# A change to a kernel

A Trainium2 kernel in raw Bass. Each change is traced through the code before it is run; then its result is given, and at the end why.

## The inputs

From the reference program:

~~~python
kernel_name = 'mk_xattn_ffn_d1_seqx_r8_1ece05'
~~~

The reference program's inputs, by name, type and shape:

~~~text
x: float32 [16, 256, 128]
ctx_768: float32 [16, 64, 96]
L0_xattn_Wq: float32 [128, 128]
L0_xattn_bq: float32 [128]
L0_xattn_Wk: float32 [96, 128]
L0_xattn_bk: float32 [128]
L0_xattn_Wv: float32 [96, 128]
L0_xattn_bv: float32 [128]
L0_xattn_Wo: float32 [128, 128]
L0_xattn_bo: float32 [128]
L0_ffn_gate_w: float32 [64, 128]
L0_ffn_gate_bias: float32 [64]
L0_ffn_eg_w: float32 [64, 64, 128]
L0_ffn_eu_w: float32 [64, 64, 128]
L0_ffn_ed_w: float32 [64, 128, 64]
L0_ffn_sg_w: float32 [128, 128]
L0_ffn_su_w: float32 [128, 128]
L0_ffn_sd_w: float32 [128, 128]
~~~

## The kernel

This version passes the check below. Parts that the changes do not touch are left out, as marked.

~~~python
from contextlib import ExitStack
import numpy as np
import concourse.bass as bass
from concourse import mybir
F32 = mybir.dt.float32
BF16 = mybir.dt.bfloat16
I32 = mybir.dt.int32
U32 = mybir.dt.uint32
ALU = mybir.AluOpType
ACT = mybir.ActivationFunctionType
AX = mybir.AxisListType
P = 128
B = 16
TPB = 2
TOK = TPB * P
KV = 64
D = 128
DC = 96
NH = 16
DH = D // NH
HP = NH // 2
VW = 2 * (DH + 1)
E = 64
INTER = 64
G = 8
TG = 4
TOPK = 6
QUAD = 4
SLOTS = 4
PAGES = E + B * TOK * TOPK // P
NQ = PAGES // QUAD
CODE, EXPERT, WEIGHT = D, D + 1, D + 2
PC = D + 3
FILL = B * TOK * TOPK // P // B
FIRST_FILL = PAGES % FILL
FILLS = PAGES // FILL
FILLS_AHEAD = 1 + (E - FIRST_FILL) // FILL + 1
NO_CODE = 1000000
SCALE = 1.0 / float(np.sqrt(DH))
EPS = 1e-5
BIG = 3.0e38
TAKEN = -1.0e38
ROUTE_STEPS = 20
PLACE_STEPS = 21
NCONST = 9
MADE = 12
def build(nc, x, ctx_rows, wq, bq, wk, bk, wv, bv, wo, bo, gate_w, gate_bias, eg, eu, ed, sg, su, sd, out, pages, results):
    with ExitStack() as ctx:
        def sb(name, shape, dt=F32):
            return ctx.enter_context(nc.sbuf_tensor(name, shape, dt))
        def ps(name, cols):
            return ctx.enter_context(nc.psum_tensor(name, [P, cols], F32))
        def sem(name):
            return ctx.enter_context(nc.semaphore(name))
# ... lines 55 to 69 left out
        before = sb("before", [P, P])
# ... lines 71 to 201 left out
        def line(ap):
            return ap.rearrange("(a n) -> a n", a=1)
        def col(ap):
            return ap.rearrange("(p a) -> p a", a=1)
        def stages(b):
            if not isinstance(b, int):
                return True, True, True, True, True, True
            return 0 <= b + 2 < B, b + 1 < B, 0 <= b < B, 1 <= b <= B, 2 <= b <= B + 1, 3 <= b
        def phase1(body):
            for b in range(-1, 4):
                body(b, b % 2)
            return range(4, B - 4, 2), range(B - 4, B + 3)
# ... lines 214 to 216 left out
            def load_ctx(b):
                for half in range(2):
                    sp.dma_start(ctx_s[half * KV:(half + 1) * KV, :], ctx_rows[bass.ds(b, 1), :, :].rearrange(
                        "a s d -> (a s) d")).then_inc(ctx_in, 16)
            def load_raw(w):
                sp.dma_start(raw_w[:, 0:2, :], eg_v[bass.ds(w, 1), :, :, :].rearrange(
                    "a p j h -> (a p) j h")).then_inc(raw_in, 16)
                sp.dma_start(raw_w[:, 2:4, :], eu_v[bass.ds(w, 1), :, :, :].rearrange(
                    "a p j h -> (a p) j h")).then_inc(raw_in, 16)
                sp.dma_start(raw_w[:, 4:6, :].rearrange("p j (e i) -> p (j e) i", e=2), ed_v[
                    bass.ds(w, 1), :, :, :].rearrange("a h e i -> (a h) e i")).then_inc(raw_in, 16)
            def prefill(k):
                sp.wait_ge(prefilled, 16 * (k + 1))
                sp.dma_start(fill_v[bass.ds(k, 1), :, :].rearrange("k p c -> (k p) c"),
                             empty[:, :, :].rearrange("p r c -> p (r c)")).then_inc(prefilled, 16)
            def load_batch(b):
                sp.wait_ge(xt_done, b + 1)
                load_ctx(b + 1)
                sp.wait_ge(wd_done, b + 1)
                load_raw(b)
# ... lines 237 to 247 left out
            sp.wait_ge(empty_ready, 1)
            sp.dma_start(pages[0:FIRST_FILL * P, :].rearrange("(p r) c -> p (r c)", p=P),
                         empty[:, 0:FIRST_FILL, :].rearrange("p r c -> p (r c)")).then_inc(prefilled, 16)
            for b in range(4):
                load_batch(b)
                prefill(2 * b)
                prefill(2 * b + 1)
            with sp.Fori(4, B - 1) as b:
                load_batch(b)
                prefill(b + 4)
            sp.wait_ge(wd_done, B)
            load_raw(B - 1)
            prefill(FILLS - 2)
            prefill(FILLS - 1)
            for t in range(TPB):
                sp.wait_ge(scattered[t], 16 * TOPK * B)
            def load_quads(i, first):
                for j in range(SLOTS):
                    q = i * SLOTS + j
                    if not first:
                        sp.wait_ge(code_ready, q - SLOTS + 1)
                    sp.dma_start(pg[j][:, :, :], quad_v[bass.ds(q, 1), :, :, :].rearrange(
                        "a p g c -> (a p) g c")).then_inc(page_in[j], 16)
            load_quads(0, True)
            with sp.Fori(1, NQ // SLOTS) as i:
                load_quads(i, False)
            for j in range(SLOTS):
                sp.wait_ge(y_out[j], 16 * QUAD * NQ // SLOTS)
            sp.wait_ge(gu_done, NQ)
            def load_results(i, first):
                for j in range(SLOTS):
                    n = i * SLOTS + j
                    if not first:
                        sp.wait_ge(summed, n - SLOTS + 1)
                    sp.dma_start(ys[j], ys_v[:, bass.ds(n * 2, 2), :, :]).then_inc(ys_in[j], 16)
            load_results(0, True)
            with sp.Fori(1, B // SLOTS) as i:
                load_results(i, False)
            sp.wait_ge(out_done, 16 * B)
        @block.gpsimd
        def _(pool):
            pool.memset(ident[:, :], 0.0).then_inc(zeroed, 1)
            pool.memset(before[:, :], 1.0).then_inc(zeroed, 1)
            pool.memset(head_mask[:, :], 1.0).then_inc(zeroed, 1)
            pool.memset(zeros[:, :], 0.0).then_inc(made, 1)
            pool.memset(eps_s[:, :], EPS).then_inc(made, 1)
            pool.memset(minus_half[:, :], -0.5).then_inc(made, 1)
            pool.memset(grp[:, :, G:], BIG).then_inc(made, 1)
            pool.memset(msk[:, :, E:], BIG).then_inc(made, 1)
            pool.wait_ge(zeroed, 3)
            pool.affine_select(out=ident[:, :], in_=ident[:, :], compare_op=ALU.not_equal, fill=1.0, base=0,
                               pattern=[[-1, P]], channel_multiplier=1).then_inc(made, 1)
            pool.affine_select(out=before[:, :], in_=before[:, :], compare_op=ALU.is_ge, fill=0.0, base=-1,
                               pattern=[[1, P]], channel_multiplier=-1).then_inc(made, 1)
            pool.affine_select(out=head_mask[:, :], in_=head_mask[:, :], compare_op=ALU.is_ge, fill=0.0, base=0,
                               pattern=[[-DH, NH]], channel_multiplier=1).then_inc(halved, 1)
            pool.wait_ge(halved, 1)
            pool.affine_select(out=head_mask[:, :], in_=head_mask[:, :], compare_op=ALU.is_ge, fill=0.0, base=DH - 1,
                               pattern=[[DH, NH]], channel_multiplier=-1).then_inc(made, 1)
            pool.iota(iota_e[:, :], [[1, E]], base=0, channel_multiplier=0,
                      allow_small_or_imprecise_dtypes=True).then_inc(made, 1)
            pool.iota(base2[:, :], [[P, E]], base=2 * P, channel_multiplier=0,
                      allow_small_or_imprecise_dtypes=True).then_inc(made, 1)
            for t in range(TPB):
                pool.iota(payload[t][:, :, CODE].bitcast(I32), [[1, TOPK]], base=t * P * TOPK - TOK * TOPK,
                          channel_multiplier=TOPK).then_inc(made, 1)
            pool.memset(v_all[:, :, :, :], 0.0).then_inc(values_zeroed, 1)
            def inverse_deviations(b, side, first, after):
                part = slice(first, after)
                pool.tensor_tensor(ve[:, part], mv[:, part, 1], eps_s[:, part], ALU.add).then_inc(ve_done, 1)
                pool.wait_ge(ve_done, b + 3)
                pool.tensor_tensor(rstd[side][:, part], ve[:, part], minus_half[:, part], ALU.pow).then_inc(rstd_done, 1)
            def centre(n, dst, part, centred):
                pool.tensor_tensor(dst[:, :, :], xb[:, bass.ds(TPB * n, TPB), :], mv[:, part, 0:1].to_broadcast([P, TPB, D]),
                                   ALU.subtract).then_inc(centred, 1)
            of_x, of_x2 = slice(0, TPB), slice(TPB, 2 * TPB)
            def expand_k(n):
                pool.wait_ge(k_ready, n + 1)
                pool.tensor_tensor(k_exp[:, :, :], k_t[:, :].unsqueeze(1).to_broadcast([P, NH, KV]),
                                   head_mask[:, :].unsqueeze(2).to_broadcast([P, NH, KV]),
                                   ALU.mult).then_inc(kexp_ready, 1)
            def wait_payload(n, t):
                pool.wait_ge(place_ready, TPB * n + t + 1)
                pool.wait_ge(payload_x, TPB * n + t + 1)
                pool.wait_ge(prefilled, 16 * (n + FILLS_AHEAD))
                pool.wait_ge(spared, TPB * n + t)
                pool.tensor_tensor(spare[:, :], zeros[:, 0:1], zeros[:, 0:1], ALU.add).then_inc(spared, 1)
            def scatter(t, ks=range(TOPK)):
                for k in ks:
                    pool.indirect_dma_start(out=pages[:, :], out_offset=bass.IndirectOffsetOnAxis(
                        ap=place_i[t][:, k:k + 1], axis=0), in_=payload[t][:, k, :], in_offset=None,
                        bounds_check=PAGES * P - 1, oob_is_err=False).then_inc(scattered[t], 16)
            def body(b, side):
                s0, s1, s2, so, s3, s4 = stages(b)
                if s3:
                    pool.wait_ge(mv2_done, TPB * (b - 1))
                    if not isinstance(b, int) or b >= 4:
                        pool.wait_ge(payload_x, TPB * (b - 3))
                    centre(b - 2, xn2[side], of_x2, x2c_ready)
                if s0:
                    pool.wait_ge(mv1_done, TPB * (b + 3))
                    pool.wait_ge(xt_done, b + 2)
                if s0 or s3:
                    inverse_deviations(b, side, 0 if s0 else TPB, 2 * TPB if s3 else TPB)
                if s3:
                    pool.wait_ge(rstd_done, b + 3)
                    pool.wait_ge(x2c_ready, b - 1)
                    pool.tensor_tensor(xn2[side][:, :, :], xn2[side][:, :, :],
                                       rstd[side][:, of_x2].unsqueeze(2).to_broadcast([P, TPB, D]), ALU.mult).then_inc(xn2_ready, TPB)
                if s0:
                    centre(b + 2, xn, of_x, xc_ready)
                if s1:
                    expand_k(b + 1)
                if s4:
                    wait_payload(b - 3, 0)
                    scatter(0)
                    wait_payload(b - 3, 1)
                    scatter(1)
            pool.wait_ge(mv1_done, TPB)
            inverse_deviations(-2, 0, 0, TPB)
            centre(0, xn, of_x, xc_ready)
            loop, last = phase1(body)
            with pool.Fori(loop.start, loop.stop, loop.step) as b:
                body(b, 0)
                body(b + 1, 1)
            for b in last:
                body(b, b % 2)
            def quads(i):
                for j in range(SLOTS):
                    q = i * SLOTS + j
                    pool.wait_ge(code_ready, q + 1)
                    pool.wait_ge(y_ready, q + 1)
                    pool.wait_ge(spared, q + TPB * B)
                    pool.tensor_tensor(spare[:, :], zeros[:, 0:1], zeros[:, 0:1], ALU.add).then_inc(spared, 1)
                    for g in range(QUAD):
                        pool.indirect_dma_start(out=results[:, :], out_offset=bass.IndirectOffsetOnAxis(
                            ap=codes[j][:, g:g + 1], axis=0), in_=y_s[j][:, g, :], in_offset=None,
                            bounds_check=B * TOK * TOPK - 1, oob_is_err=False).then_inc(y_out[j], 16)
            with pool.Fori(0, NQ // SLOTS) as i:
                quads(i)
        @block.scalar
        def _(act):
            def copy(dst, src):
                return act.activation(dst, src, ACT.Copy)
            def transposed_x(n):
                act.wait_ge(xt_done, n + 1)
                copy(xn_t[:, :], bank_q[:, 0:TOK]).then_inc(xts_ready, 1)
                copy(ctx_t[:, :], bank_q[0:DC, TOK:TOK + P]).then_inc(xts_ready, 1)
            def evacuate_qk(n):
                act.wait_ge(qkv_done, n + 1)
                act.activation(k_t[:, :], bank_q[:, TOK:TOK + KV], ACT.Identity, bias=bk_s[:, 0:1]).then_inc(k_ready, 1)
                act.activation(q_t[:, :], bank_q[:, 0:TOK], ACT.Identity, bias=bqs_s[:, 0:1], scale=SCALE).then_inc(q_ready, 1)
            def transposed_x2(n):
                act.wait_ge(x2t_done, n + 1)
                copy(x2_t[:, :], bank_r[:, 0:TOK]).then_inc(x2t_ready, 1)
                copy(x_all[:, bass.ds(n * TOK, TOK)], bank_r[:, 0:TOK]).then_inc(x2t_ready, 1)
            def exps(b, j):
                if j == 0:
                    act.wait_ge(shifted, b + 1)
                    act.activation(p_s[:, j, :], p_s[:, j, :], ACT.Exp).then_inc(p_ready, 1)
                else:
                    act.wait_ge(negated, b + 1)
                    for h in range(NH):
                        part = slice(h * KV, (h + 1) * KV)
                        last = act.activation(p_s[:, j, part], bank_s[j][:, part], ACT.Exp, bias=minus_max[:, h:h + 1])
                    last.then_inc(p_ready, 1)
            def copy_pt(b, j):
                act.wait_ge(pt_done, TPB * b + j + 1)
                copy(p_t[:, j, :], bank_s[j][:, :]).then_inc(pt_ready, 1)
            def sigmoid_exp(n):
                act.wait_ge(logit_done, n + 1)
                act.activation(sig[:, :, :].rearrange("p t e -> p (t e)"), bank_r[:, TOK:TOK + TPB * E], ACT.Exp,
                               scale=-1.0).then_inc(sig_ready, 1)
            def scale_x(n, side):
                act.wait_ge(xc_ready, n + 1)
                for t in range(TPB):
                    act.activation(xn[:, t, :], xn[:, t, :], ACT.Identity, scale=rstd[side][:, t:t + 1]).then_inc(xn_ready, 1)
            def copy_ranks(n):
                act.wait_ge(ranks_done, n + 1)
                act.wait_ge(placed, PLACE_STEPS * TPB * n)
                copy(ranks[:, :, :, :].rearrange("p a t e -> p (a t e)"), bank_r[:, 0:TOK]).then_inc(ranks_ready, 1)
            def fill_payload(n, side, t):
                act.wait_ge(xn2_ready, TPB * n + t + 1)
                act.wait_ge(scattered[t], 16 * TOPK * n)
                copy(payload[t][:, :, 0:D], xn2[side][:, t, :].unsqueeze(1).to_broadcast([P, TOPK, D])).then_inc(payload_x, 1)
            def gate_up_weights(w):
                act.wait_ge(wgu_done, w + 2)
                copy(w_gu[:, bass.ds(4 * w, 4), :].rearrange("p e (u i) -> p u e i", u=2),
                     bank_w[:, :].rearrange("p (u e i) -> p u e i", u=2, e=4)).then_inc(wgu_ready, 1)
            def down_weights(w):
                act.wait_ge(wd_done, w + 2)
                for a in range(2):
                    copy(w_d[:, bass.ds(4 * w, 4), :].rearrange("p (j a) h -> p j a h", a=2)[:, :, a, :],
                         bank_w[a * INTER:(a + 1) * INTER, 0:2 * P].rearrange("p (j h) -> p j h", j=2)).then_inc(wd_ready, 1)
            def body(b, side):
                s0, s1, s2, so, s3, s4 = stages(b)
                if s1:
                    transposed_x(b + 1)
                if s4:
                    copy_ranks(b - 3)
                    fill_payload(b - 3, 1 - side, 0)
                if s2:
                    exps(b, 0)
                if s1:
                    evacuate_qk(b + 1)
                if s2:
                    exps(b, 1)
                if s3:
                    transposed_x2(b - 2)
                if so:
                    act.wait_ge(ot_done, b)
                    copy(o_t[:, :], bank_o[:, 0:TOK]).then_inc(ot_ready, 1)
                if s2:
                    copy_pt(b, 0)
                if s3:
                    sigmoid_exp(b - 2)
                if s4:
                    fill_payload(b - 3, 1 - side, 1)
                if s2:
                    copy_pt(b, 1)
                if s0:
                    scale_x(b + 2, side)
                if s2:
                    gate_up_weights(b)
                    down_weights(b)
            act.wait_ge(gwt_done, 1)
            copy(gw_t[:, :], bank_r[:, 0:E]).then_inc(gwt_ready, 1)
            scale_x(0, 0)
            act.wait_ge(dve_made, 2)
            act.wait_ge(const_in, 16 * NCONST)
            act.wait_ge(wgu_done, 1)
            copy(sg_t[:, :], bank_w[:, 0:P]).then_inc(wgu_ready, 1)
            copy(su_t[:, :], bank_w[:, P:2 * P]).then_inc(wgu_ready, 1)
            act.wait_ge(wd_done, 1)
            copy(sd_t[:, :], bank_w[:, 0:P]).then_inc(wd_ready, 2)
            loop, last = phase1(body)
            with act.Fori(loop.start, loop.stop, loop.step) as b:
                body(b, 0)
                body(b + 1, 1)
            for b in last:
                body(b, b % 2)
            def page_x(q, j):
                act.wait_ge(pxt_done, q + 1)
                copy(pxt[j % 2][:, :], xt_ps[j % 2]).then_inc(pxt_ready, 1)
            def page_result(i, j, first):
                act.wait_ge(y_done, i * SLOTS + j + 1)
                if not first:
                    act.wait_ge(y_out[j], 16 * QUAD * i)
                act.wait_ge(code_ready, i * SLOTS + j + 1)
                for g in range(QUAD):
                    scaled = act.activation(y_s[j][:, g, :], bank_o[:, g * D:(g + 1) * D], ACT.Identity,
                                            scale=scales[j][:, g:g + 1])
                scaled.then_inc(y_ready, 1)
            def quads(i, first, last):
                for j in range(SLOTS):
                    q = i * SLOTS + j
                    act.wait_ge(gu_done, q + 1)
                    if not (first and j == 0):
                        act.wait_ge(h_ready, q)
                    act.activation(s_act[:, :, :], gu_ps[j % 2].rearrange("p (g u i) -> p g u i", g=QUAD, u=2)[:, :, 0, :],
                                   ACT.Silu).then_inc(act_ready, 1)
                    if j == 0:
                        act.wait_ge(sh_gate, i + 1)
                        act.activation(sh_act[:, :], bank_r[:, 0:TOK], ACT.Silu).then_inc(sh_silu, 1)
                    if j + 1 < SLOTS:
                        page_x(q + 1, j + 1)
                    elif not last:
                        page_x(q + 1, 0)
                    if j > 0:
                        page_result(i, j - 1, first)
                page_result(i, SLOTS - 1, first)
            act.activation(sh_act[:, 0:1], zeros[:, 0:1], ACT.Silu).then_inc(silu_loaded, 1)
            act.wait_ge(silu_loaded, 1)
            page_x(0, 0)
            quads(0, True, False)
            with act.Fori(1, NQ // SLOTS - 1) as i:
                quads(i, False, False)
            quads(NQ // SLOTS - 1, False, True)
            def store(n):
                act.wait_ge(summed, n + 1)
                act.dma_start(out_v[:, bass.ds(n * TPB, TPB), :], xb[:, bass.ds(n * TPB, TPB), :]).then_inc(out_done, 16)
            with act.Fori(0, B) as n:
                store(n)
        @block.vector
        def _(dve):
            dve.memset(empty[:, :, :], 0.0).then_inc(empty_zeroed, 1)
            dve.wait_ge(empty_zeroed, 1)
            dve.memset(empty[:, :, CODE:CODE + 1].bitcast(I32), NO_CODE).then_inc(empty_ready, 1)
            dve.wait_ge(made, MADE)
            dve.memset(fill[:, :], 0.0)
            dve.memset(ones_h[:, :], 1.0)
            for g in range(QUAD):
                dve.memset(digit[:, g:g + 1], float(E ** g))
            dve.memset(next_page[1][:, :], float(E)).then_inc(dve_made, 1)
            def x_tile(i):
                return xb[:, bass.ds(i, 1), :].rearrange("p t h -> p (t h)")
            def stats(n, t, st, st_done):
                dve.bn_stats(st[:, t, :], x_tile(TPB * n + t)).then_inc(st_done, 1)
            def aggregate(st, mv, mv_done):
                for t in range(TPB):
                    dve.bn_aggr(mv[:, t, :], st[:, t, :]).then_inc(mv_done, 1)
            def maxima(b, j):
                dve.wait_ge(scores_done, TPB * b + j + 1)
                dve.tensor_reduce(mx[:, j, :], bank_s[j][:, :].rearrange("p (h k) -> p h k", k=KV), AX.X,
                                  ALU.max).then_inc(mx_done, 1)
            def shift(b):
                dve.wait_ge(mx_done, TPB * b + 1)
                dve.tensor_tensor(p_s[:, 0, :].rearrange("p (h k) -> p h k", k=KV),
                                  bank_s[0][:, :].rearrange("p (h k) -> p h k", k=KV),
                                  mx[:, 0, :].unsqueeze(2).to_broadcast([P, NH, KV]), ALU.subtract).then_inc(shifted, 1)
            def negate(b):
                dve.wait_ge(mx_done, TPB * (b + 1))
                dve.tensor_scalar(minus_max[:, :], mx[:, 1, :], -1.0, None, ALU.mult).then_inc(negated, 1)
            def routing(n, fillers):
                at = {}
                def chained(name, ins):
                    at[name] = len(at) + 1
                    ins.then_inc(route, 1)
                def after(name):
                    dve.wait_ge(route, n * ROUTE_STEPS + at[name])
                def filler():
                    if fillers:
                        fillers.pop(0)()
                flat = lambda t: t[:, :, :].rearrange("p t e -> p (t e)")
                dve.wait_ge(sig_ready, n + 1)
                chained("one_more", dve.tensor_scalar(flat(sig), flat(sig), 1.0, None, ALU.add))
                filler()
                after("one_more")
                chained("sigmoid", dve.reciprocal(flat(score), flat(sig)))
                filler()
                after("sigmoid")
                chained("score", dve.tensor_tensor(score[:, :, :], score[:, :, :],
                                                   gb_s[:, :].unsqueeze(1).to_broadcast([P, TPB, E]), ALU.add))
                after("score")
                chained("groups", dve.tensor_reduce(grp[:, :, 0:G], score[:, :, :].rearrange("p t (g e) -> p t g e", g=G),
                                                    AX.X, ALU.max))
                after("groups")
                filler()
                for t in range(TPB):
                    chained(("top_groups", t), dve.max(grp_top[:, t, :], grp[:, t, :]))
                filler()
                after(("top_groups", 1))
                filler()
                for t in range(TPB):
                    chained(("kept", t), dve.match_replace(grp_rep[:, t, :], grp_top[:, t, :], grp[:, t, :], -BIG))
                for t in range(TPB):
                    after(("kept", t))
                    chained(("masked", t), dve.scalar_tensor_tensor(
                        out=msk[:, t, 0:E].rearrange("p (g e) -> p g e", g=G),
                        in0=grp_rep[:, t, 0:G].unsqueeze(2).to_broadcast([P, G, E // G]), scalar=TAKEN,
                        in1=score[:, t, :].rearrange("p (g e) -> p g e", g=G), op0=ALU.is_lt, op1=ALU.mult))
                filler()
                after(("masked", 1))
                filler()
                for t in range(TPB):
                    chained(("top", t), dve.max(top[:, t, :], msk[:, t, :]))
                after(("top", 1))
                chained("sum", dve.tensor_reduce(wsum[:, :], top[:, :, 8 - TOPK:8], AX.X, ALU.add))
                for t in range(TPB):
                    chained(("chosen", t), dve.match_replace(msk_rep[:, t, :], top[:, t, :], msk[:, t, :], -BIG))
                    chained(("index", t), dve.max_index(top_at[:, t, :], top[:, t, :], msk[:, t, :]))
                after("sum")
                chained("divisor", dve.tensor_scalar(wsum[:, :], wsum[:, :], 1e-8, None, ALU.add))
                after(("chosen", 1))
                dve.tensor_scalar(chosen[:, :, :], msk_rep[:, :, 0:E], TAKEN, None, ALU.is_lt).then_inc(chosen_ready, 1)
                after("divisor")
                chained("factor", dve.reciprocal(wsum[:, :], wsum[:, :]))
                after("factor")
                chained("weight", dve.tensor_tensor(weight[:, :, :], top[:, :, 8 - TOPK:8],
                                                    wsum[:, :].unsqueeze(2).to_broadcast([P, TPB, TOPK]), ALU.mult))
                assert len(at) == ROUTE_STEPS
            def find_places(n, t, late, between={}):
                at = {}
                base = PLACE_STEPS * (TPB * n + t)
                def chained(name, ins):
                    at[name] = len(at) + 1
                    ins.then_inc(placed, 1)
                    if name in between:
                        between[name]()
                def after(name):
                    dve.wait_ge(placed, base + at[name])
                dve.wait_ge(ranks_ready, n + 1)
                if not (isinstance(n, int) and n == 0 and t == 0):
                    dve.wait_ge(placed, base - TOPK)
                chained("filled_to", dve.tensor_tensor(filled_to[:, :], ranks[:, 1, t, :], fill[:, :], ALU.add))
                chained("rank", dve.tensor_tensor(rank[:, :], ranks[:, 0, t, :], fill[:, :], ALU.add))
                late()
                dve.wait_ge(scattered[t], 16 * TOPK * n)
                chained("expert", dve.tensor_copy(payload[t][:, :, EXPERT].bitcast(U32), top_at[:, t, 8 - TOPK:8]))
                chained("expert_f", dve.tensor_copy(expert_f[t][:, :], top_at[:, t, 8 - TOPK:8]))
                after("filled_to")
                chained("opens", dve.tensor_scalar(opens[:, :], filled_to[:, :], float(P), None, ALU.is_gt))
                chained("weight", dve.tensor_copy(payload[t][:, :, WEIGHT], weight[:, t, :]))
                code = payload[t][:, :, CODE].bitcast(I32)
                chained("code", dve.tensor_scalar(code, code, TOK * TOPK, None, ALU.add))
                after("rank")
                chained("row_here", dve.scalar_tensor_tensor(out=row[:, :], in0=rank[:, :], scalar=-2.0 * P, in1=base2[:, :],
                                                             op0=ALU.add, op1=ALU.add))
                after("opens")
                chained("pages", dve.tensor_tensor_scan(next_page[t][:, :], opens[:, :], zeros[:, :],
                                                        next_page[1 - t][:, E - 1:E], ALU.add, ALU.add))
                chained("fill", dve.scalar_tensor_tensor(out=fill[:, :], in0=opens[:, :], scalar=-float(P),
                                                         in1=filled_to[:, :], op0=ALU.mult, op1=ALU.add))
                after("pages")
                chained("jump", dve.scalar_tensor_tensor(out=jump[:, :], in0=next_page[t][:, :], scalar=float(P),
                                                         in1=base2[:, :], op0=ALU.mult, op1=ALU.subtract))
                after("jump")
                chained("jumped", dve.scalar_tensor_tensor(out=jumped[:, :], in0=rank[:, :], scalar=float(P), in1=jump[:, :],
                                                           op0=ALU.is_ge, op1=ALU.mult))
                chained("move", dve.scalar_tensor_tensor(out=move[:, :], in0=jump[:, :], scalar=float(P), in1=opens[:, :],
                                                         op0=ALU.add, op1=ALU.mult))
                after("jumped")
                chained("row", dve.tensor_tensor(row[:, :], row[:, :], jumped[:, :], ALU.add))
                after("move")
                chained("base2", dve.tensor_tensor(base2[:, :], base2[:, :], move[:, :], ALU.add))
                after("row")
                for k in range(TOPK):
                    chained(("pick", k), dve.scalar_tensor_tensor(
                        out=picked[:, k, :], in0=iota_e[:, :], scalar=expert_f[t][:, k:k + 1], in1=row[:, :],
                        op0=ALU.is_equal, op1=ALU.mult, accum_out=place[t][:, k:k + 1]))
                assert len(at) == PLACE_STEPS
            def places_to_int(n, t):
                dve.wait_ge(placed, PLACE_STEPS * (TPB * n + t + 1))
                dve.tensor_copy(place_i[t][:, :], place[t][:, :]).then_inc(place_ready, 1)
            def v_block(n, h):
                dve.wait_ge(q_ready, n + 1)
                rows = slice(h * KV, (h + 1) * KV)
                dve.tensor_copy(v_all[rows, bass.ds(n, 1), :, h * (DH + 1):h * (DH + 1) + DH].rearrange("p b a d -> p (b a) d"),
                                bank_q[rows, TOK + KV:TOK + KV + D].rearrange("p (a h d) -> p a h d", h=2, d=DH)[
                                    :, :, h, :]).then_inc(vblk_ready, 1)
            pv = bank_o[:, 0:TPB * HP * VW].rearrange("p (h e) -> p h e", e=DH + 1)
            def sum_inverse(b):
                dve.wait_ge(pv_done, b + 1)
                dve.reciprocal(rsum[:, :], pv[:, :, DH]).then_inc(rsum_done, 1)
            def divide_by_sum(b):
                dve.wait_ge(rsum_done, b + 1)
                dve.tensor_tensor(o_s[:, :, :], pv[:, :, 0:DH], rsum[:, :].unsqueeze(2).to_broadcast([P, TPB * NH, DH]),
                                  ALU.mult).then_inc(o_ready, 1)
            def add_attention(b):
                dve.wait_ge(wo_done, b + 1)
                xt = xb[:, bass.ds(TPB * b, TPB), :]
                dve.tensor_tensor(xt, bank_o[:, TOK:2 * TOK].rearrange("p (t h) -> p t h", h=D), xt, ALU.add).then_inc(x2_done, 1)
            def residual_stats(n):
                for t in range(TPB):
                    stats(n, t, st2, st2_done)
            def first_stats(n, t):
                if t == 0:
                    dve.wait_ge(mv1_done, TPB * n)
                stats(n, t, st1, st1_done)
            def body(b, side):
                s0, s1, s2, so, s3, s4 = stages(b)
                if s3:
                    dve.wait_ge(x2_done, b - 1)
                if s2:
                    maxima(b, 0)
                if s3:
                    residual_stats(b - 2)
                    dve.wait_ge(st2_done, TPB * (b - 1))
                    dve.wait_ge(rstd_done, b + 2)
                if s0:
                    dve.wait_ge(st1_done, TPB * (b + 3))
                    dve.wait_ge(xc_ready, b + 2)
                if s2:
                    shift(b)
                    maxima(b, 1)
                if s3:
                    aggregate(st2, mv2, mv2_done)
                if s0:
                    aggregate(st1, mv1, mv1_done)
                if s2:
                    negate(b)
                if s4:
                    find_places(b - 3, 0, lambda: None)
                if so:
                    sum_inverse(b - 1)
                if s4:
                    places_to_int(b - 3, 0)
                if so:
                    divide_by_sum(b - 1)
                if s4:
                    find_places(b - 3, 1, lambda: None)
                nothing = lambda: None
                fillers = [(lambda: places_to_int(b - 3, 1)) if s4 else nothing, (lambda: add_attention(b - 1)) if so else nothing]
                if not isinstance(b, int) or b + 3 < B:
                    fillers += [lambda: first_stats(b + 3, 0), nothing, lambda: first_stats(b + 3, 1)]
                if s1:
                    fillers += [lambda: v_block(b + 1, 0), lambda: v_block(b + 1, 1)]
                if s3:
                    routing(b - 2, fillers)
                for step in fillers:
# ... lines 738 to 762 left out
            def pack_experts(i, j, n):
                dve.wait_ge(page_in[j], 16 * (i + 1))
                if not (isinstance(n, int) and n == 0):
                    dve.wait_ge(packed, n)
                dve.tensor_tensor(digits[:, :], pg[j][0:1, :, EXPERT].bitcast(I32), digit[:, :], ALU.mult).then_inc(digits_done, 1)
                dve.wait_ge(digits_done, n + 1)
                with nc.allow_low_precision(reason="whole numbers below 2 ** 24 are exact in float32"):
                    dve.tensor_reduce(expert_i[j][:, :], digits[:, :], AX.X, ALU.add).then_inc(packed, 1)
# ... lines 771 to 803 left out
            def combine(i, first):
                for j in range(SLOTS):
                    n = i * SLOTS + j
                    dve.wait_ge(ys_in[j], 16 * (i + 1))
                    if not (first and j == 0):
                        dve.wait_ge(summed, n)
                    dve.tensor_reduce(routed[:, :, :], ys[j].rearrange("p t k h -> p t h k"), AX.X, ALU.add).then_inc(added, 1)
                    dve.wait_ge(added, n + 1)
                    xt = xb[:, bass.ds(TPB * n, TPB), :]
                    dve.tensor_tensor(xt, routed[:, :, :], xt, ALU.add).then_inc(summed, 1)
# ... lines 814 to 817 left out
        def _(pe):
            def transposes(outs, ins, done):
                for o, i in zip(outs, ins):
                    k = i.shape[0]
                    last = pe.transpose(o, i, ident[0:k, 0:k])
                last.then_inc(done, 1)
            def mm(dst, w, v):
                return pe.matmul(dst, w, v, start=True, stop=True)
            def transpose_x(n):
                pe.wait_ge(xn_ready, TPB * (n + 1))
                pe.wait_ge(ctx_in, 32 * (n + 1))
                pe.wait_ge(q_ready, n)
                pe.wait_ge(vblk_ready, 2 * n)
                transposes([bank_q[:, t * P:(t + 1) * P] for t in range(TPB)] + [bank_q[0:DC, TOK:TOK + P]],
                           [xn[:, t, :] for t in range(TPB)] + [ctx_s[:, :]], xt_done)
            def project(n):
                pe.wait_ge(xts_ready, 2 * (n + 1))
                mm(bank_q[:, 0:TOK], wq_s[:, :], xn_t[:, :])
                mm(bank_q[:, TOK:TOK + KV], wk_s[:, :], ctx_t[:, 0:KV])
                mm(bank_q[:, TOK + KV:TOK + KV + D], ctx_t[:, :], wv_s[:, :]).then_inc(qkv_done, 1)
            def transpose_x2(n, side):
                pe.wait_ge(xn2_ready, TPB * (n + 1))
                pe.wait_ge(ranks_ready, n)
                transposes([bank_r[:, t * P:(t + 1) * P] for t in range(TPB)], [xn2[side][:, t, :] for t in range(TPB)], x2t_done)
            def logits(n):
                pe.wait_ge(x2t_ready, 2 * (n + 1))
                for t in range(TPB):
                    last = mm(bank_r[:, TOK + t * E:TOK + (t + 1) * E], x2_t[:, t * P:(t + 1) * P], gw_t[:, :])
                last.then_inc(logit_done, 1)
            def count_choosers(n):
                pe.wait_ge(chosen_ready, n + 1)
                m = chosen[:, :, :].rearrange("p t e -> p (t e)")
                mm(bank_r[:, 0:TPB * E], before_h[:, :], m)
                mm(bank_r[:, TPB * E:2 * TPB * E], ones_h[:, :], m).then_inc(ranks_done, 1)
            def gate_up_weights(w, slots):
                pe.wait_ge(raw_in, 48 * (w + 1))
                pe.wait_ge(wd_ready, 2 * w)
                transposes([bank_w[:, i * P:(i + 1) * P] for i in range(len(slots))], [raw_w[:, s, :] for s in slots], wgu_done)
            def down_weights(w):
                pe.wait_ge(wgu_ready, w + 2)
                transposes([bank_w[:, i * P:(i + 1) * P] for i in range(2)], [raw_w[:, 4 + i, :] for i in range(2)], wd_done)
            def scores(b, j):
                pe.wait_ge(q_ready, b + 1)
                pe.wait_ge(kexp_ready, b + 1)
                if not (isinstance(b, int) and b == 0):
                    pe.wait_ge(pt_ready, TPB * (b - 1) + j + 1)
                for half in range(2):
                    last = mm(bank_s[j][:, half * 512:(half + 1) * 512], q_t[:, j * P:(j + 1) * P],
                              k_exp[:, half * HP:(half + 1) * HP, :].rearrange("p h k -> p (h k)"))
                last.then_inc(scores_done, 1)
            def transpose_p(b, j):
                pe.wait_ge(p_ready, TPB * b + j + 1)
                transposes([bank_s[j][:, a * P:(a + 1) * P] for a in range(HP)],
                           [p_s[:, j, a * P:(a + 1) * P] for a in range(HP)], pt_done)
            def values(b, j):
                pe.wait_ge(pt_ready, TPB * b + j + 1)
                for a in range(HP):
                    at = (j * HP + a) * VW
                    last = mm(bank_o[:, at:at + VW], p_t[:, j, a * P:(a + 1) * P],
                              v_all[:, bass.ds(b, 1), a, :].rearrange("p b d -> p (b d)"))
                return last
            def body(b, side):
                s0, s1, s2, so, s3, s4 = stages(b)
                if s1:
                    transpose_x(b + 1)
                if so:
                    pe.wait_ge(vblk_ready, 2 * b)
                    pe.wait_ge(x2_done, b - 1)
                    values(b - 1, 0)
                if s4:
                    count_choosers(b - 3)
                if s1:
                    project(b + 1)
                if so:
                    values(b - 1, 1).then_inc(pv_done, 1)
                if s3:
                    transpose_x2(b - 2, side)
                if so:
                    pe.wait_ge(o_ready, b)
# ... lines 897 to 899 left out
                if s2:
                    transpose_p(b, 0)
                if s3:
                    logits(b - 2)
                if so:
# ... lines 905 to 934 left out
            def page_x(i, j):
                pe.wait_ge(page_in[j], 16 * (i + 1))
                transposes([xt_ps[j % 2][:, g * P:(g + 1) * P] for g in range(QUAD)], [pg[j][:, g, 0:D] for g in range(QUAD)],
                           pxt_done)
            def experts(j):
                v = nc.values_load(expert_i[j][0:1, 0:1], engines=(mybir.EngineType.PE,), min_val=0, max_val=E ** QUAD - 1,
                                   skip_runtime_bounds_check_because="it packs four results of max_index over E experts")
                return [(v // E ** g) % E for g in range(QUAD)]
            def gate_up(q, j, e):
                pe.wait_ge(pxt_ready, q + 1)
                for g in range(QUAD):
                    last = mm(gu_ps[j % 2][:, g * P:(g + 1) * P], pxt[j % 2][:, g * P:(g + 1) * P],
                              w_gu[:, bass.ds(e[g], 1), :].rearrange("p e i -> p (e i)"))
                last.then_inc(gu_done, 1)
            def transpose_h(q, j, first):
                pe.wait_ge(h_ready, q + 1)
                if not first:
                    pe.wait_ge(ht_ready, q)
                transposes([bank_q[:, g * P:(g + 1) * P] for g in range(QUAD // 2)],
                           [h_s[j % 2][:, 2 * g:2 * g + 2, :].rearrange("p g i -> p (g i)") for g in range(QUAD // 2)], ht_done)
            def down(q, j, e, first):
                pe.wait_ge(ht_ready, q + 1)
                if not first:
                    pe.wait_ge(y_ready, q)
                for g in range(QUAD):
                    last = mm(bank_o[:, g * D:(g + 1) * D], h_t[j % 2][:, g, :],
                              w_d[:, bass.ds(e[g], 1), :].rearrange("p e h -> p (e h)"))
                last.then_inc(y_done, 1)
# ... lines 963 to 1003 left out
INPUTS = ["x", "ctx_768", "L0_xattn_Wq", "L0_xattn_bq", "L0_xattn_Wk", "L0_xattn_bk", "L0_xattn_Wv", "L0_xattn_bv",
          "L0_xattn_Wo", "L0_xattn_bo", "L0_ffn_gate_w", "L0_ffn_gate_bias", "L0_ffn_eg_w", "L0_ffn_eu_w",
          "L0_ffn_ed_w", "L0_ffn_sg_w", "L0_ffn_su_w", "L0_ffn_sd_w"]
def kernel(**inputs):
# ... lines 1008 to 1011 left out
    for name in INPUTS:
        a = np.ascontiguousarray(inputs[name])
        arrays[f"in_{name}"] = a
        args.append(nc.dram_tensor(f"in_{name}", a.shape, mybir.dt.from_np(a.dtype), kind="ExternalInput").ap())
    args.append(nc.dram_tensor("out_x", (B, TOK, D), F32, kind="ExternalOutput").ap())
    args.append(nc.dram_tensor("pages", (PAGES * P, PC), F32, kind="Internal").ap())
    args.append(nc.dram_tensor("results", (B * TOK * TOPK, D), F32, kind="Internal").ap())
# ... lines 1019 to 1021 left out
~~~

## The check

Each version is built for the chip and then run in the instruction-level simulator with its race detector on. The run must end, and the outputs must be finite and agree with the reference within bounds. A version can fail by a data race, a semaphore race, a deadlock, NaN or inf, wrong values, a read of memory that it has not written, or a refusal by the build. The simulator fills memory that was never written with NaN and refuses most reads of bytes that still belong to an earlier tile.

## Change 1, to the kernel above

~~~diff
--- before.py
+++ after.py
@@ -445,9 +445,10 @@
                     transposed_x(b + 1)
                 if s4:
                     copy_ranks(b - 3)
-                    fill_payload(b - 3, 1 - side, 0)
                 if s2:
                     exps(b, 0)
+                if s4:
+                    fill_payload(b - 3, 1 - side, 0)
                 if s1:
                     evacuate_qk(b + 1)
                 if s2:
@@ -465,8 +466,6 @@
                     fill_payload(b - 3, 1 - side, 1)
                 if s2:
                     copy_pt(b, 1)
-                if s0:
-                    scale_x(b + 2, side)
                 if s2:
                     gate_up_weights(b)
                     down_weights(b)
~~~

### Trace

1. The diff by hunk, all in `body` of the ACT block.
   - Hunk 1 moves `fill_payload(b - 3, 1 - side, 0)` from before `exps(b, 0)` to after it. It touches `payload[0]`, `xn2`, `p_s` and the semaphores `xn2_ready`, `scattered[0]`, `payload_x`, `shifted`, `p_ready`.
   - Hunk 2 deletes `if s0: scale_x(b + 2, side)`. It touches `xn`, `rstd[side]`, `xc_ready` (waited) and `xn_ready` (incremented).

2. Hunk 1, the order of waits. `fill_payload(n, side, 0)` waits `xn2_ready >= TPB * n + 1` and `scattered[0] >= 96 * n`. `exps(b, 0)` waits `shifted >= b + 1`. Could the ACT queue now stall on `shifted` while DVE needs `payload_x`? In the DVE body, `shift(b)` comes before `find_places(b - 3, 0, ...)`, and `find_places` waits `ranks_ready`, `placed` and `scattered`. `copy_ranks` still stands ahead of both moved parts. What `shift(b)` needs is `mx_done`, so `scores_done`, which the PE issues from `k_exp`, `q_t` and the earlier `pt_ready`. Pool has a wait `payload_x >= TPB * (b - 3)` for b >= 4, which at trip b asks for fills up to n = b - 4 only, and those come from the preceding ACT trip. The reorder shows no cycle in the printed lines.

3. Hunk 1, the data. The reads of `xn2[1 - side]` and the writes to `payload[0]` keep their own waits, and the count on `payload_x` keeps its order (t = 0, then t = 1 later in the trip). `exps(b, 0)` touches only `p_s`. Nothing is shared between the exchanged pieces.

4. Hunk 2, who else raises `xn_ready`. The printed increment is `act.activation(xn[:, t, :], ..., scale=rstd[side][:, t:t + 1]).then_inc(xn_ready, 1)` inside `scale_x`. The calls left are one: `scale_x(0, 0)` in the ACT prologue. It runs two activations, so `xn_ready` ends at 2. Pool's `centre` raises `xc_ready`, not `xn_ready`. Left-out DVE and PE lines could in principle name `xn_ready`, but no printed line outside `scale_x` does, and the passing code needed exactly 2 per batch: 16 batches, n = 0 from the prologue and n = 1..15 from `body` with b = -1..13.

5. Hunk 2, who waits for it. `transpose_x(n)` has `pe.wait_ge(xn_ready, TPB * (n + 1))`.
   - PE `body(-1)`: `s1` holds (b + 1 = 0), so `transpose_x(0)` waits 2, which is met. `xt_done` becomes 1, and `project(0)` follows `transposed_x(0)` on ACT.
   - PE `body(0)`: `transpose_x(1)` waits 4. The value is 2, and the removed call at b = -1, `scale_x(1, 1)`, was its source. The wait cannot be met.

6. What the other engines do then. Is there a way past the stalled PE?
   - ACT `body(0)` begins with `transposed_x(1)`: `act.wait_ge(xt_done, 2)`, while `xt_done` stays 1. ACT stops.
   - Pool `body(-1)` waits `mv1_done >= 4` and `xt_done >= 1`, writes `rstd[1]`, does `centre(1, ...)` and `expand_k(0)`. `body(0)` waits `xt_done >= 2` and stops.
   - DVE `body(0)` reaches `maxima(0, 0)`, waiting `scores_done >= 1`. PE `scores(0, 0)` is expected under `s2`, at b = 0; its call is among the left-out lines, but `transpose_x(1)` leads that trip. DVE stops.
   - SP `load_batch(1)` waits `xt_done >= 2` and stops.

7. Could a race be met before the stall? `xn` is overwritten by `centre(1, ...)` only after `xt_done >= 1`, so after `transpose_x(0)` has read it. `scale_x(0, 0)` reads `xn` and `rstd[0]` after `xc_ready >= 1`, unchanged from before. `rstd[0]` would next be rewritten at Pool `body(0)`, behind `xt_done >= 2`, never reached. The un-normalised `xn` of batch 1 is therefore never consumed, so wrong values do not arise either.

8. Weighing. The move in hunk 1 first acts at b = 3, which is not reached. Hunk 2 leaves `transpose_x(1)` waiting for `xn_ready` of 4 with only 2 ever posted, on every schedule. SP, Pool, ACT and DVE all block behind it. No output is written. The forecast is a hang, D.

Verdict before the run: it deadlocks (chance of passing: 2 in 100).

### Result

The version deadlocked.

~~~text
DeadlockException: Deadlock detected!
simulate(): machine quiescent with 24 timeline(s) still parked — deadlock:
  core 0 I-1088: parked on SemWait { wait: SyncWait { sync_type: semaphore, id: 127, ant_name: Some("xt_done"), wait_mode: sem_ge_imm, wait_value: Some(2), wait_reg: None }, receive_overhead_ns: 8 }
  core 0 I-1928: parked on SemWait { wait: SyncWait { sync_type: semaphore, id: 131, ant_name: Some("q_ready"), wait_mode: sem_ge_imm, wait_value: Some(2), wait_reg: None }, receive_overhead_ns: 7 }
[cut]
~~~

## Trying a fix

Step 5 found it: without `scale_x(b + 2, side)`, `transpose_x(1)` cannot get `xn_ready` 4. Hence `xt_done` never reaches the 2 in I-1088's wait, and `project(1)` and `evacuate_qk(1)` never bring `q_ready` to I-1928's 2. The message is cut before any `xn_ready` line.

~~~diff
--- before.py
+++ after.py
@@ -467,4 +467,6 @@
                 if s2:
                     copy_pt(b, 1)
+                if s0:
+                    scale_x(b + 2, side)
                 if s2:
                     gate_up_weights(b)
~~~

The restored call posts two on `xn_ready` for each of batches 1 to 15, so the prologue's two bring the total to 32, and the scaling by `rstd` returns. The move of `fill_payload` stays and first acts at b = 3. Its risk is a cycle through `shifted`, but `shift(b)` needs no fill of that trip, and Pool's early `payload_x` wait counts fills of earlier trips only. The left-out PE lines leave a small doubt. Chance of passing: 95 in 100.

The patched version passed the check.

The patched version passed, so the restored call cures the fault. It stands where the deleted call stood, so the patch takes hunk 2 back whole and keeps only hunk 1. The move of `fill_payload` stays and now ran past b = 3, in the simulator only, since the patched version was not run on a chip. The patched version is the passing kernel with that move alone, so its run tests the move by itself. The forecast's "`shift(b)` needs no fill of that trip" rests partly on left-out PE lines that place `scores`.

## Why change 1 failed

The rule comes from the code: a wait above the sum of all increments never ends. Before the change, `body` called `scale_x` for b = -1..13, one call for each of batches 1 to 15, so every `transpose_x(n)` had its two increments. A chip would hang too, since the Trainium skill's "Debugging Trainium Hangs" counts unsatisfiable semaphore waits among the usual causes.

The trace in hindsight. The forecast was right, by the true cause. Steps 4 and 5 decided it.

Step 6 is likely false on DVE: "reaches `maxima(0, 0)` ... DVE stops". The parked `q_ready` wait fits `v_block(1, 0)`, later in DVE `body(0)`, so `scores(0, 0)` had probably run before the stalled transpose. That placement rested on left-out PE lines. The step also contradicts itself: with DVE stopped there, `mv1_done` would stay at 4 and Pool would park on `mv1_done` >= 6, ahead of its `xt_done` >= 2.

The first run shows the hang and says nothing of hunk 1's move, which first acts at b = 3. The patched version keeps that move and passed, which agrees with steps 2 and 3.

To carry over. When a change removes a call from a pipelined loop body, add up the remaining increments of each semaphore that call raises and compare the sum with every wait on that semaphore, on whatever engine and in whatever trip. Here the surviving prologue call satisfied only the wait of the first batch.
